# A change to a kernel

A Trainium2 kernel in raw Bass. Each change is traced through the code before it is run; then its result is given, and at the end why.

## The inputs

From the reference program:

~~~python
kernel_name = 'mk_adaln_d2_jaxref_r8_c6f0e7'
~~~

The reference program's inputs, by name, type and shape:

~~~text
L0_attn_x: float32 [1, 2048, 128]
L0_attn_delta: float32 [128, 2, 1]
L0_attn_alpha: float32 [128, 2, 1]
L0_attn_beta: float32 [128, 2, 1]
L0_attn_gamma: float32 [128, 2]
L0_attn_omega: float32 [128]
L0_ffn_norm_w: float32 [128]
L0_ffn_wq: float32 [128, 2048]
L0_ffn_keys: float32 [8, 32, 2, 128]
L0_ffn_expert_down: float32 [1024, 128]
L0_ffn_expert_up: float32 [1024, 128]
L0_c: float32 [1, 128]
L0_wmod: float32 [128, 768]
L1_attn_W_qkv: float32 [128, 384]
L1_attn_b_qkv: float32 [384]
L1_attn_ln_w: float32 [128]
L1_attn_ln_b: float32 [128]
L1_ffn_wqkv: float32 [2, 128, 1536]
L1_ffn_q_scale: float32 [2, 64]
L1_ffn_k_scale: float32 [2, 64]
L1_ffn_wo: float32 [2, 512, 128]
L1_ffn_ln_g: float32 [2, 128]
L1_ffn_ln_b: float32 [2, 128]
L1_ffn_w1: float32 [2, 128, 682]
L1_ffn_b1: float32 [2, 682]
L1_ffn_w2: float32 [2, 341, 128]
L1_ffn_b2: float32 [2, 128]
L1_c: float32 [1, 128]
L1_wmod: float32 [128, 768]
~~~

## The kernel

This version passes the check below. Parts that the changes do not touch are left out, as marked.

~~~python
from contextlib import ExitStack
import numpy as np
import concourse.bass as bass
from concourse import mybir
from concourse.alu_op_type import AluOpType as ALU
ACT = mybir.ActivationFunctionType
AX_X = mybir.AxisListType.X
F32 = mybir.dt.float32
BF16 = mybir.dt.bfloat16
P = 128
T = 2048
D = 128
TILE = 128
NT = T // TILE
CH = 512
NC = T // CH
CT = CH // TILE
EPS = 1e-5
EH, NK, TOPK = 8, 32, 16
NE = NK * NK
EB = NE // P
CAND = sum(TOPK // (i + 1) for i in range(TOPK))
SPAN = 32
LAYERS, H, DH, WIN = 2, 8, 64, 64
INNER = H * DH
QK_SCALE = 8.0
KEYS = WIN + TILE
HID = D * 4 * 2 // 3
HB = [(0, P), (P, P), (2 * P, HID - 2 * P)]
MASKED = -1e37
LOWEST = -3.0e38
def build(nc, x, delta, alpha, beta, gamma, omega, norm_w, wq, keys, e_down, e_up, c0, wmod0,
          w_qkv, b_qkv, ln_w, ln_b, wqkv, q_scale, k_scale, wo, ln_g, ln_bb, w1, b1, w2, b2,
          c1, wmod1, rotary, out):
    with ExitStack() as ctx:
        def sb(name, shape, dt=F32):
            return ctx.enter_context(nc.sbuf_tensor(name, shape, dt))
        def sem(name):
            return ctx.enter_context(nc.semaphore(name))
        PS = ctx.enter_context(nc.psum_tensor("PS", [P, 8 * CH], F32))
        def bank(b, n=CH):
            return PS[:, b * CH:b * CH + n]
        arena = sb("arena", [P, 9 * NE])
        def carve(start, *shape):
            n = int(np.prod(shape))
            v = arena[:, start:start + n]
            return v.rearrange("p (a b) -> p a b", a=shape[0]) if len(shape) == 2 else v
        x_tok = sb("x_tok", [P, NT, D])
# ... lines 49 to 51 left out
        ZB = sb("ZB", [P, 1 + T])
        ident = sb("ident", [P, P])
        ident_bf = sb("ident_bf", [P, P], BF16)
# ... lines 55 to 65 left out
        rotL = sb("rotL", [P, NT, 4 * DH])
        flat = rotL[:, :, :].rearrange("p a b -> p (a b)")
# ... lines 68 to 77 left out
        wqkv_s = sb("wqkv_s", [P, LAYERS, 3 * INNER])
        wo_s = sb("wo_s", [P, LAYERS, INNER // P, D])
        w1_s = sb("w1_s", [P, LAYERS, 2 * HID])
        w2_s = sb("w2_s", [P, LAYERS, 3, D])
        b1_s = sb("b1_s", [P, LAYERS, 6])
# ... lines 83 to 95 stand in the diff
            counted.extend(made)
            return made
        ld_x, ld_mod, ld_w0, ld_w1, ld_early, ld_late = (
# ... lines 99 to 101 left out
        pool_step, dve_step = sem("pool_step"), sem("dve_step")
        CD, CA, CB, CG, CO, CN, CBQ, CBK, CLW, CLB, CC = 0, 2, 4, 6, 8, 9, 10, 11, 12, 13, 14
# ... lines 104 to 122 left out
        for l in range(LAYERS):
# ... lines 124 to 128 left out
            for j, s in enumerate((q_scale, k_scale)):
                row = s[l:l + 1, :]
# ... lines 131 to 137 left out
        xT_ps, xT_done, tr_ps, tr_done = count("xT_ps xT_done tr_ps tr_done")
        fold_ps, fold_done, rot_ready = count("fold_ps fold_done rot_ready")
        cen_ready, sq_ready, var_ready, ln_ready = count("cen_ready sq_ready var_ready ln_ready")
        rstd_ready, nrm_ready, aff_ready = count("rstd_ready nrm_ready aff_ready")
        y_ready, silu_ready, x1_done = count("y_ready silu_ready x1_done")
# ... lines 143 to 157 stand in the diff
        ysum, silu_s = carve(2 * CH, 2, CH), carve(4 * CH, 2, CH)
        xn = sb("xn", [P, 2, TILE])
        sims = sb("sims", [P, 2, 2 * EH * NK])
        rest = sb("rest", [P, 2 * EH, NK])
        srt = sb("srt", [P, 2 * EH, TOPK])
        cand = sb("cand", [P, EH, CAND])
        cand2 = sb("cand2", [P, EH, CAND])
# ... lines 165 to 171 stand in the diff
        q1 = sb("q1", [P, 2, TILE])
        k1 = sb("k1", [P, 2, TILE])
        v1 = sb("v1", [P, 2, D])
        sc = sb("sc", [P, 2, TILE + SPAN])
        sq2 = carve(0 * NE, 2 * INNER)
        ss = sb("ss", [P, 2 * H])
        lnss = sb("lnss", [P, 2 * H])
        rr = sb("rr", [P, 2 * H])
# ... lines 180 to 195 stand in the diff
        hh = carve(3 * CH, 3, CH)
        fin = carve(4 * NE, 2, CH)
        def turns(eng, base, ahead, step):
            looped = (NT - ahead) // 2
            with eng.Fori(0, looped) as p:
                for u in range(2):
                    step(2 * p + (base + u), u, (2 * p + u) * TILE, NT)
            for t in range(2 * looped, NT):
                step(base + t, t % 2, t * TILE, NT - 1 - t)
# ... lines 205 to 207 left out
        def plain(eng):
            eng.sem_inc(passed, 1)
        def cols_at(buf, off, n, rows=slice(0, P)):
            return buf[rows, bass.ds(off, n)]
        def place(h):
            return (h % 2) * (H // 2) + h // 2
# ... lines 214 to 219 stand in the diff
            for s in counted:
                sp.sem_inc(s, START)
            sp.dma_start(x_tok[:, :, :], x[0].rearrange("(n p) d -> p n d", p=P)).then_inc(ld_x, 16)
# ... lines 223 to 240 left out
            for c in range(NC):
                sp.wait_ge(fin_out, START + c + 1)
                sp.dma_start(o_v[:, c * CT:(c + 1) * CT, :], x_tok[:, c * CT:(c + 1) * CT, :]).then_inc(stored, 16)
# ... lines 244 to 247 left out
        def _(pool):
            n = [0]
            def step(ins):
                n[0] += 1
                ins.then_inc(pool_step, 1)
                pool.wait_ge(pool_step, n[0])
# ... lines 254 to 257 left out
            step(nc.gpsimd.memset(ema[:, :], 0.0))
            step(nc.gpsimd.affine_select(out=ident[:, :], in_=ident[:, :], compare_op=ALU.not_equal, fill=1.0,
                                         base=0, pattern=[[-1, P]], channel_multiplier=1))
            nc.gpsimd.tensor_tensor(center[:, :], center[:, :], ident[:, :], ALU.add).then_inc(const_ready, 1)
            nc.gpsimd.memset(band[:, :], 1.0)
# ... lines 263 to 273 stand in the diff
            step(nc.gpsimd.affine_select(out=own, in_=own, compare_op=ALU.is_ge, fill=0.0,
                                         base=SPAN - 1, pattern=[[-1, P]], channel_multiplier=1))
# ... lines 276 to 287 stand in the diff
                                              rscale[:, l:l + 1, :].to_broadcast([P, NT, 4 * DH]), ALU.mult)
                ins.then_inc(rot_ready, 1)
            def pair_sums(t, u, off, left):
                pool.wait_ge(sim_ready, t + (START + 1))
                for h in range(EH):
                    pool.wait_ge(kept_ready, t * EH + (START + h - 3))
                    a = sims[:, u, h * NK:(h + 1) * NK].unsqueeze(2).to_broadcast([P, NK, NK])
                    b = sims[:, u, (EH + h) * NK:(EH + h + 1) * NK].unsqueeze(1).to_broadcast([P, NK, NK])
                    nc.gpsimd.tensor_tensor(sums[:, h % 4, :].rearrange("p (a b) -> p a b", a=NK), a, b,
                                            ALU.add).then_inc(sum_ready, 1)
            turns(pool, 0, 0, pair_sums)
            pool.wait_ge(ld_late, N_LATE)
            pool.wait_ge(ld_w1, N_W1)
            pool.wait_ge(fold_ps, START + 1)
            for l in range(LAYERS):
# ... lines 303 to 315 stand in the diff
            for dst, src in small[0:EARLY]:
                act.dma_start(dst, src, allow_slow_non_contiguous=True).then_inc(ld_early, 16)
            for c in range(NC):
                act.wait_ge(xT_ps, START + c + 1)
                A.copy(XT[:, c * CH:(c + 1) * CH], bank(c)).then_inc(xT_done, 1)
# ... lines 321 to 326 left out
            def norm(k, dst, scale, bias, free=None):
# ... lines 328 to 330 left out
                for u in range(2):
                    act.wait_ge(var_ready, k + (START + u + 1))
                    act.wait_ge(nrm_ready, k + (START + u - 1))
                    A.activation(rstd[:, u, :], bank(2 + u), ACT.Ln, bias=eps_c[:, 0:1]).then_inc(ln_ready, 1)
                for u in range(2):
                    act.wait_ge(ln_ready, k + (START + u + 1))
                    A.activation(rstd[:, u, :], rstd[:, u, :], ACT.Exp, scale=-0.5).then_inc(rstd_ready, 1)
                for u in range(2):
# ... lines 339 to 341 left out
                    A.activation(dst(u), nrm[:, u, :], ACT.Identity, scale=scale, bias=bias).then_inc(aff_ready, 1)
# ... lines 343 to 345 left out
            for g in range(7):
# ... lines 347 to 349 left out
                A.copy(dst, bank(4 + g % 2).rearrange("p (a b) -> p a b", a=4)).then_inc(tr_done, 1)
            act.wait_ge(fold_ps, START + 1)
            A.copy(fold[:, :], bank(6)).then_inc(fold_done, 1)
# ... lines 353 to 385 left out
            A.copy(xn[:, 1, :], HT[:, TILE:2 * TILE]).then_inc(xn_ready, 1)
# ... lines 387 to 397 left out
            def copy_hc(t, u, off):
                act.wait_ge(qkv_ps, t + (START - 1))
                plain(act)
                A.copy(hc[:, u, :], cols_at(HT, off, TILE)).then_inc(hc_ready, 1)
            def bias_qk(t, u):
# ... lines 403 to 405 left out
                A.activation(k1[:, u, :], bank(u)[:, TILE:2 * TILE], ACT.Identity,
                             bias=cols[:, CBK:CBK + 1]).then_inc(qk_ready, 1)
            act.wait_ge(aff_ready, START + 3 * NC)
            A.copy(hc[:, 0, :], HT[:, 0:TILE]).then_inc(hc_ready, 1)
            A.copy(hc[:, 1, :], HT[:, TILE:2 * TILE]).then_inc(hc_ready, 1)
            bias_qk(0, 0)
            def band_attend(t, u, off, left):
# ... lines 413 to 418 left out
                A.copy(cols_at(HT, off, TILE), bank(4 + u, TILE)).then_inc(ctx_done, 1)
# ... lines 420 to 423 left out
            for l in range(LAYERS):
                base = NT * l
                act.wait_ge(*((za_done, START + NC * l) if l else (aff_ready, START + 5 * NC)))
                def shifted(t, u, off):
                    act.wait_ge(v2_ps, t + (START - 1))
                    plain(act)
                    A.copy(hc[0:DH, u, :], cols_at(ZA, off + 1, TILE, slice(0, DH)))
                    A.copy(hc[DH:P, u, :], cols_at(ZA, off, TILE, slice(DH, P))).then_inc(hs_ready, 1)
# ... lines 432 to 440 stand in the diff
                    act.wait_ge(lnss_ready, t + (START + 1))
                    act.wait_ge(rotq_ready, t + START)
                    act.wait_ge(rotk_ready, t + START)
# ... lines 444 to 464 stand in the diff
                inv_norms(base)
# ... lines 466 to 472 stand in the diff
                    copy_pT(t)
                    if left >= 1:
                        copy_kT(t + 1, 1 - u)
# ... lines 476 to 485 stand in the diff
                        shifted(t + 3, 1 - u, off + 3 * TILE)
                turns(act, base, 3, attend)
                chunk_pairs(act, 5 + l, lambda k, c: norm(k, lambda u: cols_at(HT, (c + u) * CH, CH),
                                                          cols[:, CLG + l:CLG + l + 1], cols[:, CLBB + l:CLBB + l + 1]))
                with act.Fori(NC * l, NC * (l + 1)) as c:
                    for b, (o, m) in enumerate(HB):
                        act.wait_ge(up_ps, c * 3 + (START + b + 1))
                        act.wait_ge(hh_ready, c * 3 + (START + b - 2))
                        A.activation(gate[0:m, b, :], PS[0:m, (5 + b % 2) * CH:(6 + b % 2) * CH], ACT.Gelu,
                                     bias=b1_s[0:m, l, 3 + b:4 + b]).then_inc(gate_ready, 1)
                if l < LAYERS - 1:
                    exp_and_ln()
            for c in range(NC):
                act.wait_ge(finT_ps, START + c + 1)
                A.copy(x_tok[:, c * CT:(c + 1) * CT, :], bank(c % 2).rearrange("p (a b) -> p a b", a=CT)).then_inc(fin_out, 1)
        @block.tensor
        def _(pe):
            def mm(o, w, m, start=True, stop=True):
                return nc.tensor.matmul(o, w, m, start=start, stop=stop)
            def add(o, w, m, start=False):
                return nc.tensor.matmul(o, w, m, start=start, stop=True, skip_group_check=True)
# ... lines 507 to 544 left out
            ins.then_inc(fold_ps, 1)
# ... lines 546 to 558 left out
            def hidden(t, u):
                pe.wait_ge(gelu_ready, t + START)
                for e in range(EB):
                    ins = mm(PS[:, 2 * CH + e * P:2 * CH + (e + 1) * P], downT[:, e * P:(e + 1) * P], xn[:, u, :])
                ins.then_inc(hid_ps, 1)
            def weights(t):
# ... lines 565 to 571 stand in the diff
                        pe.wait_ge(kept_used, t * EH + (START + EH))
                        pe.sem_inc(weightT_ps, 1)
            def experts_out(t, u):
# ... lines 575 to 593 left out
            pe.wait_ge(x2_done, START + NT)
# ... lines 595 to 609 left out
            def context(t, u):
# ... lines 611 to 615 left out
                add(o[:, 0:SPAN], v1[:, 1 - u, :], sc[:, u, TILE:TILE + SPAN]).then_inc(ctx_ps, 1)
# ... lines 617 to 625 left out
            pe.wait_ge(ctx_done, START + NT)
# ... lines 627 to 630 left out
            for l in range(LAYERS):
                base = NT * l
                def project_qk(t, u):
                    pe.wait_ge(hs_ready, t + (START + 1))
                    pe.wait_ge(qT_ready, t + START)
                    pe.wait_ge(kT_ready, t + START)
# ... lines 637 to 643 stand in the diff
                    pe.wait_ge(rotk_ready, t + (START + 1))
                    pe.wait_ge(sq2_ready, t + (START + 1))
                    for g in range(H):
                        ins = nc.tensor.transpose(PS[:, 4 * CH + g * P:4 * CH + (g + 1) * P], ra[:, g * P:(g + 1) * P], ident[:, :])
# ... lines 648 to 692 stand in the diff
                project_qk(base, 0)
                turn_qk(base)
                masked_scores(base, 0, mask0_bf)
                project_qk(base + 1, 1)
# ... lines 697 to 713 stand in the diff
                    pe.wait_ge(aff_ready, START + (6 + l) * NC)
                    hn = cols_at(HT, (c - NC * l) * CH, CH)
                    for b, (o, m) in enumerate(HB):
# ... lines 717 to 721 left out
                        mm(PS[0:m, (5 + b % 2) * CH:(6 + b % 2) * CH], w1_s[:, l, HID + o:HID + o + m], hn).then_inc(up_ps, 1)
# ... lines 723 to 735 left out
        def _(dve):
            V = nc.vector
            n = [0]
            def step(ins):
                n[0] += 1
                ins.then_inc(dve_step, 1)
                dve.wait_ge(dve_step, n[0])
# ... lines 743 to 750 left out
            for op, s, b in ((ALU.mult, 1, ALU.max), (ALU.mult, 0, None)):
                for l in range(2):
                    for j in (2, 5):
# ... lines 754 to 756 left out
                        else:
                            ins = V.tensor_tensor(mod[:, o:o + 1], mod[:, o:o + 1], sgn[:, o:o + 1], op)
# ... lines 759 to 767 left out
            def norm(k):
                for u in range(2):
                    dve.wait_ge(rstd_ready, k + (START + u + 1))
                    dve.wait_ge(aff_ready, k + (START + u - 1))
                    V.tensor_tensor(nrm[:, u, :], bank(u), rstd[:, u, :], ALU.mult).then_inc(nrm_ready, 1)
            chunk_pairs(dve, 0, lambda k, c: norm(k))
            def ema_scan(c):
# ... lines 775 to 786 left out
                V.scalar_tensor_tensor(out=ysum[:, u, :], in0=scan2[:, :], scalar=ema[:, 3:4], in1=ysum[:, u, :],
                                       op0=ALU.mult, op1=ALU.add).then_inc(y_ready, 1)
            def ema_out(c):
                dve.wait_ge(silu_ready, START + c + 1)
                xt = XT[:, c * CH:(c + 1) * CH]
                V.scalar_tensor_tensor(out=xt, in0=silu_s[:, c % 2, :], scalar=mod[:, 2:3], in1=xt,
                                       op0=ALU.mult, op1=ALU.add).then_inc(x1_done, 1)
# ... lines 794 to 798 left out
            def rms(k, c):
                norm(k)
                for u in range(2):
                    dve.wait_ge(rms_ready, c + (START + u + 1))
                    V.scalar_tensor_tensor(out=cols_at(HT, (c + u) * CH, CH), in0=h2[:, u, :], scalar=cols[:, CN:CN + 1],
# ... lines 804 to 810 stand in the diff
                dve.wait_ge(eout_ps, t + START)
                V.tensor_tensor(hidw[:, :], PS[:, 4 * CH:6 * CH], gelu_s[:, u, :], ALU.mult).then_inc(hidw_ready, 1)
            def residual(t, u, off):
                dve.wait_ge(eout_ps, t + (START + 1))
                xt = cols_at(XT, off, TILE)
                V.scalar_tensor_tensor(out=xt, in0=bank(6 + u, TILE), scalar=mod[:, 5:6], in1=xt,
                                       op0=ALU.mult, op1=ALU.add).then_inc(x2_done, 1)
            def peer(t, u, off, left, first=False):
                done = [0]
                def link(ins):
                    done[0] += 1
                    ins.then_inc(dve_step, 1)
                    dve.wait_ge(dve_step, t * PER + (before + done[0]))
                    if not first:
                        plain(dve)
                dve.wait_ge(sim_ready, t + (START + 1))
# ... lines 827 to 871 stand in the diff
            peer(0, 0, 0, NT, first=True)
            peer(1, 1, TILE, NT)
            with dve.Fori(1, NT // 2) as p:
# ... lines 875 to 882 left out
            def bias_v(t, u):
                dve.wait_ge(qkv_ps, t + (START + 1))
                dve.wait_ge(ctx_ps, t + START)
                V.tensor_tensor(v1[:, u, :], bank(6 + u, TILE), bv_b[:, :], ALU.add).then_inc(v_ready, 1)
            bias_v(0, 0)
            def band_attend(t, u, off, left):
                dve.wait_ge(score_ps, t + (START + 1))
                V.scalar_tensor_tensor(out=sc[:, u, :], in0=bank(2 + u, TILE + SPAN), scalar=1.0 / float(np.sqrt(D * SPAN)),
                                       in1=band[:, :], op0=ALU.mult, op1=ALU.mult).then_inc(score_ready, 1)
# ... lines 892 to 894 left out
            def norm_out(k, c):
                norm(k)
                for u in range(2):
                    dve.wait_ge(aff_ready, k + (START + u + 1))
                    xt = cols_at(XT, (c + u) * CH, CH)
                    V.scalar_tensor_tensor(out=xt, in0=h2[:, u, :], scalar=mod[:, 8:9], in1=xt,
                                           op0=ALU.mult, op1=ALU.add).then_inc(x3_done, 1)
            chunk_pairs(dve, 3, norm_out)
            chunk_pairs(dve, 4, lambda k, c: norm(k))
            for l in range(LAYERS):
                base = NT * l
                dve.wait_ge(rot_ready, START + l + 1)
                q4 = PS[:, 4 * CH:6 * CH].rearrange("p (j h d) -> p j h d", j=2, h=H)
# ... lines 908 to 924 stand in the diff
                    dve.wait_ge(sq2_ready, t + (START + 1))
                    V.tensor_reduce(ss[:, :], sq2[:, :].rearrange("p (g d) -> p g d", d=DH), AX_X, ALU.add).then_inc(sssum_ready, 1)
# ... lines 927 to 929 left out
                    v = ra[:, 0:INNER].rearrange("p (g d) -> p g d", d=DH)
                    V.tensor_tensor(v, v, rr[:, 0:H].unsqueeze(2).to_broadcast([P, H, DH]), ALU.mult).then_inc(rotq_ready, 1)
                def copy_qT(t):
# ... lines 933 to 971 stand in the diff
                turns(dve, base, 2, attend)
                def shift(k, c):
                    for u in range(2):
                        off = (c + u) * CH
                        dve.wait_ge(cen_ready, k + (START + u - 1))
                        V.tensor_copy(zs[0:DH, u, :], cols_at(ZB, off + 1, CH, slice(0, DH)))
                        V.tensor_copy(zs[DH:P, u, :], cols_at(ZB, off, CH, slice(DH, P))).then_inc(zs_ready, 1)
                    norm(k)
                chunk_pairs(dve, 5 + l, shift)
                with dve.Fori(NC * l, NC * (l + 1)) as c:
                    off = (c - NC * l) * CH
                    dve.wait_ge(down_ps, c + START)
                    for b, (o, m) in enumerate(HB):
                        dve.wait_ge(gate_ready, c * 3 + (START + b + 1))
                        V.scalar_tensor_tensor(out=hh[0:m, b, :], in0=PS[0:m, (3 + b % 2) * CH:(4 + b % 2) * CH],
                                               scalar=b1_s[0:m, l, b:b + 1], in1=gate[0:m, b, :],
                                               op0=ALU.add, op1=ALU.mult).then_inc(hh_ready, 1)
                    dve.wait_ge(down_ps, c + (START + 1))
                    V.scalar_tensor_tensor(out=cols_at(ZA, off + 1, CH), in0=bank(7), scalar=cols[:, CB2 + l:CB2 + l + 1],
                                           in1=cols_at(ZB, off + 1, CH), op0=ALU.add, op1=ALU.add).then_inc(za_done, 1)
            for c in range(NC):
                dve.wait_ge(finT_ps, START + c - 1)
                V.scalar_tensor_tensor(out=fin[:, c % 2, :], in0=ZA[:, c * CH + 1:(c + 1) * CH + 1], scalar=mod[:, 11:12],
                                       in1=XT[:, c * CH:(c + 1) * CH], op0=ALU.mult, op1=ALU.add).then_inc(fin_ready, 1)
def rotary_tables():
# ... lines 997 to 1002 left out
    base = (half + f(0.4 * DH)) / f(1.4 * DH)
    power = (t - f(T // 2)) / f(WIN // 2)
    scale = np.power(base[None, :], power[:, None]).astype(f)
    scale = np.concatenate([scale, scale], -1)
# ... lines 1007 to 1027 left out
~~~

## The check

Each version is built for the chip and then run in the instruction-level simulator with its race detector on. The run must end, and the outputs must be finite and agree with the reference within bounds. A version can fail by a data race, a semaphore race, a deadlock, NaN or inf, wrong values, a read of memory that it has not written, or a refusal by the build. The simulator fills memory that was never written with NaN and refuses most reads of bytes that still belong to an earlier tile.

## Change 1, to the kernel above

~~~diff
--- before.py
+++ after.py
@@ -83,13 +83,13 @@
         rot_s = sb("rot_s", [P, NT, 4 * DH])
         rscale = sb("rscale", [P, LAYERS, 4 * DH])
         band = sb("band", [P, P + SPAN])
-        mask_bf = sb("mask_bf", [P, KEYS], BF16)
-        mask0_bf = sb("mask0_bf", [P, KEYS], BF16)
+        mask_bf = sb("mask_bf", [P, KEYS + WIN], BF16)
+        mask0_bf = sb("mask0_bf", [P, KEYS + WIN], BF16)
         sq_s = sb("sq_s", [P, 2, CH])
         rstd = sb("rstd", [P, 2, CH])
         nrm = sb("nrm", [P, 2, CH])
         h2 = sb("h2", [P, 2, CH])
-        START = 4
+        START = 8
         counted = []
         def count(names):
             made = [sem(n) for n in names.split()]
@@ -143,15 +143,15 @@
         h2sq_ready, ms_ready, rmsln_ready, rms_ready, xn_done = count("h2sq_ready ms_ready rmsln_ready rms_ready xn_done")
         xn_ready, sim_ps, sim_ready, hid_ps, gelu_ready = count("xn_ready sim_ps sim_ready hid_ps gelu_ready")
         weightT_ps, hidw_ready, eout_ps, x2_done = count("weightT_ps hidw_ready eout_ps x2_done")
-        sum_ready, kept_ready, kept_used = count("sum_ready kept_ready kept_used")
+        sum_ready, kept_ready, kept_used, thr_ready = count("sum_ready kept_ready kept_used thr_ready")
         hc_ready, qkv_ps, qk_ready, v_ready = count("hc_ready qkv_ps qk_ready v_ready")
         score_ps, score_ready, ctx_ps, ctx_done, x3_done = count("score_ps score_ready ctx_ps ctx_done x3_done")
         hs_ready, qk2_ps, v2_ps, v2_ready, sq2_ready, ss_ready = count("hs_ready qk2_ps v2_ps v2_ready sq2_ready ss_ready")
         lnss_ready, r_ready, rot1_ready, rotq_ready, rotk_ready = count("lnss_ready r_ready rot1_ready rotq_ready rotk_ready")
         ra_ready, sssum_ready, mx_ready, rinv_ready = count("ra_ready sssum_ready mx_ready rinv_ready")
         qkT_ps, qT_ready, kT_ready, sim2_ps, max_ready, p_ready = count("qkT_ps qT_ready kT_ready sim2_ps max_ready p_ready")
-        pT_ps, pT_ready, pTw_ready, pv_ps, o_ready = count("pT_ps pT_ready pTw_ready pv_ps o_ready")
-        oT_ps, oT_ready, wo_ps, zb_done = count("oT_ps oT_ready wo_ps zb_done")
+        pT_ps, pT_ready, pTo_ready, pTw_ready, pv_ps, pn_ready = count("pT_ps pT_ready pTo_ready pTw_ready pv_ps pn_ready")
+        kw_ready, vw_ready, oT_ready, wo_ps, zb_done = count("kw_ready vw_ready oT_ready wo_ps zb_done")
         zs_ready, up_ps, gate_ready, hh_ready, down_ps, za_done = count("zs_ready up_ps gate_ready hh_ready down_ps za_done")
         fin_ready, finT_ps, fin_out = count("fin_ready finT_ps fin_out")
         scan1, scan2 = carve(0, CH), carve(CH, CH)
@@ -165,7 +165,8 @@
         top = sb("top", [P, EH, TOPK])
         thr = sb("thr", [P, EH])
         sums = carve(0, 4, NE)
-        kept = carve(4 * NE, 2, NE)
+        tok = x_tok[:, :, :].rearrange("p a b -> p (a b)")
+        kept = [v[:, i * NE:(i + 1) * NE] for v, m in ((arena[:, 4 * NE:6 * NE], 2), (flat, 4), (tok, 2)) for i in range(m)]
         gelu_s = carve(6 * NE, 2, NE)
         hidw = carve(8 * NE, NE)
         hc = sb("hc", [P, 2, TILE])
@@ -180,16 +181,16 @@
         ra = carve(1 * NE, 2 * INNER)
         rb = carve(2 * NE, 2 * INNER)
         qT = sb("qT", [P, H // 2, TILE])
-        kT = sb("kT", [P, 2, H // 2, TILE])
-        v2 = sb("v2", [P, 2, INNER])
+        kT = sb("kT", [P, 2, H // 2, WIN + KEYS])
+        v2 = carve(6 * NE + 3 * H * WIN, INNER)
+        vw = sb("vw", [P, 2, INNER])
         mx = sb("mx", [P, H])
         nmx = sb("nmx", [P, H])
-        pr = sb("pr", [P, WIN + H * KEYS])
+        pr = carve(6 * NE, H // 2, 2 * KEYS)
         rsum = sb("rsum", [P, H])
         rinv = sb("rinv", [P, H])
         pT = carve(3 * NE, H, TILE)
-        pTw = carve(4 * NE, H, TILE)
-        o_s = carve(5 * NE, INNER)
+        pTw = carve(4 * NE, H // 2, TILE)
         oT = carve(5 * NE + INNER, INNER // P, TILE)
         zs = carve(3 * NE, 2, CH)
         gate = carve(0, 3, CH)
@@ -214,6 +215,8 @@
         def scores_of(h):
             o = (place(h) // 2) * CH + (place(h) % 2) * KEYS
             return PS[:, o:o + KEYS]
+        def keys_of(row, odd):
+            return row[:, 0:KEYS] if odd else row[:, WIN:WIN + KEYS]
         block = ctx.enter_context(nc.Block())
         @block.sync
         def _(sp):
@@ -263,11 +266,11 @@
             nc.gpsimd.memset(mask_bf[:, :], 0.0)
             nc.gpsimd.memset(k1[:, :, :], 0.0)
             nc.gpsimd.memset(v1[:, :, :], 0.0)
-            nc.gpsimd.memset(kT[:, 1, :, :], 0.0)
-            nc.gpsimd.memset(v2[:, 1, :], 0.0)
+            nc.gpsimd.memset(kT[:, 0, :, 0:WIN], 0.0)
+            nc.gpsimd.memset(kT[:, 0, :, KEYS:KEYS + WIN], 0.0)
+            nc.gpsimd.memset(vw[:, 0, :], 0.0)
             nc.gpsimd.memset(ZA[:, 0:1], 0.0)
-            nc.gpsimd.memset(ZB[:, 0:1], 0.0)
-            step(nc.gpsimd.memset(pr[:, 0:WIN], 0.0))
+            step(nc.gpsimd.memset(ZB[:, 0:1], 0.0))
             own = band[:, 0:P]
             step(nc.gpsimd.affine_select(out=own, in_=own, compare_op=ALU.is_ge, fill=0.0,
                                          base=0, pattern=[[1, P]], channel_multiplier=-1))
@@ -276,12 +279,15 @@
             prev = band[:, P:P + SPAN]
             step(nc.gpsimd.affine_select(out=prev, in_=prev, compare_op=ALU.is_ge, fill=0.0,
                                          base=SPAN - 1 - P, pattern=[[-1, SPAN]], channel_multiplier=1))
-            step(nc.gpsimd.affine_select(out=mask_bf[:, :], in_=mask_bf[:, :], compare_op=ALU.is_ge, fill=MASKED,
+            m, m0 = mask_bf[:, 0:KEYS], mask0_bf[:, 0:KEYS]
+            step(nc.gpsimd.affine_select(out=m, in_=m, compare_op=ALU.is_ge, fill=MASKED,
                                          base=WIN, pattern=[[-1, KEYS]], channel_multiplier=1))
-            step(nc.gpsimd.affine_select(out=mask_bf[:, :], in_=mask_bf[:, :], compare_op=ALU.is_ge, fill=MASKED,
+            step(nc.gpsimd.affine_select(out=m, in_=m, compare_op=ALU.is_ge, fill=MASKED,
                                          base=0, pattern=[[1, KEYS]], channel_multiplier=-1))
-            step(nc.gpsimd.affine_select(out=mask0_bf[:, :], in_=mask_bf[:, :], compare_op=ALU.is_ge, fill=MASKED,
+            step(nc.gpsimd.affine_select(out=m0, in_=m, compare_op=ALU.is_ge, fill=MASKED,
                                          base=-WIN, pattern=[[1, KEYS]], channel_multiplier=0))
+            nc.gpsimd.tensor_copy(mask_bf[:, KEYS:KEYS + WIN], mask_bf[:, 0:WIN])
+            nc.gpsimd.tensor_copy(mask0_bf[:, KEYS:KEYS + WIN], mask0_bf[:, 0:WIN])
             nc.gpsimd.tensor_copy(ident_bf[:, :], ident[:, :]).then_inc(masks_ready, 1)
             def rotary_table(l):
                 ins = nc.gpsimd.tensor_tensor(rotL[:, :, :], rot_s[:, :, :],
@@ -303,13 +309,34 @@
                 if l:
                     pool.wait_ge(rot1_ready, START + NT * l)
                 rotary_table(l)
-                def scale_k(t, u, off, left):
+                def scale_k(t):
                     pool.wait_ge(ra_ready, t + (START + 1))
                     pool.wait_ge(r_ready, t + (START + 1))
                     v = ra[:, INNER:2 * INNER].rearrange("p (g d) -> p g d", d=DH)
                     nc.gpsimd.tensor_tensor(v, v, rr[:, H:2 * H].unsqueeze(2).to_broadcast([P, H, DH]),
                                             ALU.mult).then_inc(rotk_ready, 1)
-                turns(pool, NT * l, 0, scale_k)
+                def keep_window(t, u):
+                    pool.wait_ge(kT_ready, t + (START + 1))
+                    plain(pool)
+                    nc.gpsimd.tensor_copy(kT[0:DH, 1 - u, :, KEYS:KEYS + WIN], kT[0:DH, u, :, TILE:KEYS])
+                    nc.gpsimd.tensor_copy(kT[DH:P, 1 - u, :, 0:WIN], kT[DH:P, u, :, TILE:KEYS]).then_inc(kw_ready, 1)
+                def keep_values(t, u):
+                    pool.wait_ge(v2_ready, t + (START + 1))
+                    plain(pool)
+                    nc.gpsimd.tensor_copy(vw[0:WIN, 1 - u, :], v2[WIN:P, :])
+                    nc.gpsimd.tensor_copy(vw[WIN:P, 1 - u, :], v2[WIN:P, :]).then_inc(vw_ready, 1)
+                base = NT * l
+                scale_k(base)
+                keep_window(base, 0)
+                scale_k(base + 1)
+                keep_values(base, 0)
+                def attend(t, u, off, left):
+                    if left >= 1:
+                        keep_window(t + 1, 1 - u)
+                        keep_values(t + 1, 1 - u)
+                    if left >= 2:
+                        scale_k(t + 2)
+                turns(pool, base, 2, attend)
         @block.scalar
         def _(act):
             A = nc.scalar
@@ -432,9 +459,10 @@
                 def squares(t):
                     act.wait_ge(rot1_ready, t + (START + 1))
                     A.activation(sq2[:, :], PS[:, 4 * CH:6 * CH], ACT.Square).then_inc(sq2_ready, 1)
-                def copy_v(t, u):
+                def copy_v(t):
                     act.wait_ge(v2_ps, t + (START + 1))
-                    A.copy(v2[:, u, :], bank(6)).then_inc(v2_ready, 1)
+                    act.wait_ge(vw_ready, t + START)
+                    A.copy(v2[:, :], bank(6)).then_inc(v2_ready, 1)
                 def inv_norms(t):
                     act.wait_ge(ss_ready, t + (START + 1))
                     A.activation(lnss[:, :], ss[:, :], ACT.Ln).then_inc(lnss_ready, 1)
@@ -444,21 +472,20 @@
                     A.activation(rr[:, :], lnss[:, :], ACT.Exp, scale=-0.5).then_inc(r_ready, 1)
                 def copy_kT(t, u):
                     act.wait_ge(qkT_ps, t + (START + 1))
-                    A.copy(kT[:, u, :, :], bank(5).rearrange("p (a b) -> p a b", a=H // 2)).then_inc(kT_ready, 1)
+                    A.copy(kT[:, u, :, WIN:KEYS], bank(5).rearrange("p (a b) -> p a b", a=H // 2)).then_inc(kT_ready, 1)
                 def exps(t):
-                    act.wait_ge(max_ready, t + (START + 1))
-                    for h in range(H):
-                        ins = A.activation(pr[:, WIN + h * KEYS:WIN + (h + 1) * KEYS], scores_of(h), ACT.Exp,
-                                           scale=QK_SCALE, bias=nmx[:, place(h):place(h) + 1],
-                                           accum_out=rsum[:, h:h + 1])
-                        if h % 4 == 3:
-                            ins.then_inc(p_ready, 1)
+                    for j in range(2):
+                        act.wait_ge(max_ready, 2 * t + (START + j + 1))
+                        for h in range(j, H, 2):
+                            ins = A.activation(pr[:, h // 2, j * KEYS:(j + 1) * KEYS], scores_of(h), ACT.Exp, scale=QK_SCALE, bias=nmx[:, place(h):place(h) + 1],
+                                               accum_out=rsum[:, place(h):place(h) + 1])
+                        ins.then_inc(p_ready, 1)
                 def copy_pT(t):
-                    act.wait_ge(pT_ps, t + (START + 1))
-                    A.copy(pT[:, :, :], PS[:, 0:2 * CH].rearrange("p (a b) -> p a b", a=H)).then_inc(pT_ready, 1)
+                    act.wait_ge(pT_ps, 3 * t + (START + 1))
+                    A.copy(pT[:, 0:H // 2, :], bank(0).rearrange("p (a b) -> p a b", b=TILE)).then_inc(pT_ready, 1)
                 def copy_oT(t):
-                    act.wait_ge(oT_ps, t + (START + 1))
-                    A.copy(oT[:, :, :], bank(7).rearrange("p (a b) -> p a b", a=INNER // P)).then_inc(oT_ready, 1)
+                    act.wait_ge(pv_ps, t + (START + 1))
+                    A.copy(oT[:, :, :], bank(6).rearrange("p (a b) -> p a b", a=INNER // P)).then_inc(oT_ready, 1)
                 shifted(base, 0, 0)
                 shifted(base + 1, 1, TILE)
                 squares(base)
@@ -466,7 +493,7 @@
                 copy_kT(base, 0)
                 exps(base)
                 squares(base + 1)
-                copy_v(base, 0)
+                copy_v(base)
                 inv_norms(base + 1)
                 shifted(base + 2, 0, 2 * TILE)
                 def attend(t, u, off, left):
@@ -476,10 +503,10 @@
                     copy_oT(t)
                     if left >= 1:
                         exps(t + 1)
+                    if left >= 1:
+                        copy_v(t + 1)
                     if left >= 2:
                         squares(t + 2)
-                    if left >= 1:
-                        copy_v(t + 1, 1 - u)
                     if left >= 2:
                         inv_norms(t + 2)
                     if left >= 3:
@@ -565,7 +592,7 @@
                 for h in range(EH):
                     pe.wait_ge(kept_ready, t * EH + (START + h + 1))
                     for e in range(EB):
-                        ins = add(PS[:, 4 * CH + e * P:4 * CH + (e + 1) * P], kept[:, h % 2, e * P:(e + 1) * P],
+                        ins = add(PS[:, 4 * CH + e * P:4 * CH + (e + 1) * P], kept[h][:, e * P:(e + 1) * P],
                                   ident[:, :], start=(h == 0 and e % 4 == 0))
                     ins.then_inc(kept_used, 1)
                     if h == EH - 1:
@@ -637,7 +664,7 @@
                     mm(bank(4), hc[:, u, :], wqkv_s[:, l, 0:INNER])
                     mm(bank(5), hc[:, u, :], wqkv_s[:, l, INNER:2 * INNER]).then_inc(qk2_ps, 1)
                 def project_v(t, u):
-                    pe.wait_ge(o_ready, t + START)
+                    pe.wait_ge(oT_ready, t + START)
                     mm(bank(6), hc[:, u, :], wqkv_s[:, l, 2 * INNER:3 * INNER]).then_inc(v2_ps, 1)
                 def turn_qk(t):
                     pe.wait_ge(rotq_ready, t + (START + 1))
@@ -648,45 +675,47 @@
                     ins.then_inc(qkT_ps, 1)
                 def masked_scores(t, u, m):
                     pe.wait_ge(pT_ready, t + START)
+                    pe.wait_ge(pTo_ready, t + START)
                     pe.wait_ge(pTw_ready, t + START)
                     for h in range(H):
-                        add(scores_of(h), ident_bf[:, :], m[:, :], start=(place(h) % 2 == 0))
+                        add(scores_of(h), ident_bf[:, :], keys_of(m, h % 2), start=(place(h) % 2 == 0))
                     pe.wait_ge(qT_ready, t + (START + 1))
                     pe.wait_ge(kT_ready, t + (START + 1))
-                    for h in range(H):
-                        rows = slice(DH * (h % 2), DH * (h % 2) + DH)
-                        add(scores_of(h)[:, 0:WIN], qT[rows, h // 2, :], kT[rows, 1 - u, h // 2, WIN:TILE])
-                        ins = add(scores_of(h)[:, WIN:KEYS], qT[rows, h // 2, :], kT[rows, u, h // 2, :])
-                    ins.then_inc(sim2_ps, 1)
+                    pe.wait_ge(kw_ready, t + START)
+                    for j in range(2):
+                        for h in range(j, H, 2):
+                            rows = slice(DH * j, DH * j + DH)
+                            ins = add(scores_of(h), qT[rows, h // 2, :], keys_of(kT[rows, u, h // 2, :], j))
+                        ins.then_inc(sim2_ps, 1)
                 def turn_p(t):
-                    for h in range(H):
-                        if h % 4 == 0:
-                            pe.wait_ge(p_ready, 2 * t + (START + h // 4 + 1))
-                            if h == 0:
-                                pe.wait_ge(p_ready, 2 * t + (START + 2))
-                        o = WIN + h * KEYS
-                        nc.tensor.transpose(PS[:, h * P:(h + 1) * P], pr[:, o + WIN:o + KEYS], ident[:, :])
-                        ins = nc.tensor.transpose(PS[:, 2 * CH + h * P:2 * CH + (h + 1) * P], pr[:, o - WIN:o + WIN], ident[:, :])
-                    ins.then_inc(pT_ps, 1)
+                    for j in range(3):
+                        if j < 2:
+                            pe.wait_ge(pn_ready, 2 * t + (START + j + 1))
+                        for g in range(H // 2):
+                            o = (0, TILE + 2 * WIN, TILE)[j]
+                            ins = nc.tensor.transpose(bank(j)[:, g * P:(g + 1) * P], pr[:, g, o:o + P], ident[:, :])
+                        ins.then_inc(pT_ps, 1)
                 def weigh_v(t, u):
-                    pe.wait_ge(pT_ready, t + (START + 1))
+                    pe.wait_ge(v2_ready, t + (START + 1))
+                    pe.wait_ge(vw_ready, t + START)
+                    for j in range(2):
+                        pe.wait_ge((pT_ready, pTo_ready)[j], t + (START + 1))
+                        for g in range(H // 2):
+                            h = 2 * g + j
+                            add(bank(6)[DH * j:DH * j + DH, g * P:(g + 1) * P], v2[:, h * DH:(h + 1) * DH],
+                                pT[:, (H // 2) * j + g, :], start=(g == 0))
                     pe.wait_ge(pTw_ready, t + (START + 1))
-                    pe.wait_ge(v2_ready, t + (START + 1))
-                    for h in range(H):
-                        o = bank(6)[:, h * DH:(h + 1) * DH]
-                        add(o, pT[:, h, :], v2[:, u, h * DH:(h + 1) * DH], start=(h == 0))
-                    for h in range(H):
-                        o = bank(6)[:, h * DH:(h + 1) * DH]
-                        ins = add(o, pTw[WIN:P, h, :], v2[WIN:P, 1 - u, h * DH:(h + 1) * DH])
+                    plain(pe)
+                    for j in range(2):
+                        rows = slice(WIN * j, WIN * j + WIN)
+                        for g in range(H // 2):
+                            h = 2 * g + j
+                            ins = add(bank(6)[DH * j:DH * j + DH, g * P:(g + 1) * P], vw[rows, u, h * DH:(h + 1) * DH],
+                                      pTw[rows, g, :])
                     ins.then_inc(pv_ps, 1)
-                def turn_o(t):
-                    pe.wait_ge(o_ready, t + (START + 1))
-                    pe.wait_ge(zb_done, t + START)
-                    for g in range(INNER // P):
-                        ins = nc.tensor.transpose(bank(7)[:, g * P:(g + 1) * P], o_s[:, g * P:(g + 1) * P], ident[:, :])
-                    ins.then_inc(oT_ps, 1)
                 def project_o(t):
                     pe.wait_ge(oT_ready, t + (START + 1))
+                    pe.wait_ge(zb_done, t + START)
                     for g in range(INNER // P):
                         ins = mm(bank(7, TILE), wo_s[:, l, g, :], oT[:, g, :], g == 0, g == INNER // P - 1)
                     ins.then_inc(wo_ps, 1)
@@ -697,17 +726,15 @@
                 project_v(base, 0)
                 def attend(t, u, off, left):
                     turn_p(t)
+                    weigh_v(t, u)
                     if left >= 1:
                         turn_qk(t + 1)
-                    weigh_v(t, u)
-                    if left >= 1:
                         masked_scores(t + 1, 1 - u, mask_bf)
-                    turn_o(t)
                     if left >= 2:
                         project_qk(t + 2, u)
+                    project_o(t)
                     if left >= 1:
                         project_v(t + 1, 1 - u)
-                    project_o(t)
                 turns(pe, base, 2, attend)
                 chunk_pairs(pe, 5 + l, lambda k, c: norm(k, lambda u: zs[:, u, :], (zs_ready, c + NC * l)))
                 with pe.Fori(NC * l, NC * (l + 1)) as c:
@@ -804,7 +831,7 @@
                                            in1=rstd[:, u, :], op0=ALU.mult, op1=ALU.mult).then_inc(xn_done, 1)
             chunk_pairs(dve, 1, rms)
             before = n[0]
-            PER = 8
+            PER = 13
             def hidden_weights(t, u):
                 dve.wait_ge(weightT_ps, t + (START + 1))
                 dve.wait_ge(gelu_ready, t + (START + 1))
@@ -827,45 +854,52 @@
                 if not first:
                     plain(dve)
                 s = sims[:, u, :].rearrange("p (g k) -> p g k", k=NK)
-                G = range(2 * EH)
-                for g in G:
-                    ins = V.max(srt[:, g, 0:8], s[:, g, :])
-                link(ins)
-                for g in G:
-                    ins = V.match_replace(out=rest[:, g, :], in_to_replace=srt[:, g, 0:8], in_values=s[:, g, :],
-                                          imm_value=LOWEST)
-                link(ins)
-                for g in G:
-                    ins = V.max(srt[:, g, 8:16], rest[:, g, :])
-                link(ins)
+                def stages(n, *ops):
+                    due = [None, None]
+                    for i, op in enumerate(ops):
+                        for lot in range(2):
+                            if due[lot] is not None:
+                                dve.wait_ge(dve_step, t * PER + (before + due[lot]))
+                                if not first:
+                                    plain(dve)
+                            for g in range(lot * n // 2, (lot + 1) * n // 2):
+                                ins = op(g)
+                            done[0] += 1
+                            ins.then_inc(dve_step, 1)
+                            due[lot] = done[0]
+                    dve.wait_ge(dve_step, t * PER + (before + done[0]))
+                    if not first:
+                        plain(dve)
+                stages(2 * EH,
+                       lambda g: V.max(srt[:, g, 0:8], s[:, g, :]),
+                       lambda g: V.match_replace(out=rest[:, g, :], in_to_replace=srt[:, g, 0:8], in_values=s[:, g, :],
+                                                 imm_value=LOWEST),
+                       lambda g: V.max(srt[:, g, 8:16], rest[:, g, :]))
                 A, B = srt[:, 0:EH, :], srt[:, EH:2 * EH, :]
                 o = 0
                 for i in range(5):
                     m = TOPK // (i + 1)
                     V.tensor_tensor(cand[:, :, o:o + m], A[:, :, i:i + 1].to_broadcast([P, EH, m]), B[:, :, 0:m], ALU.add)
                     o += m
-                for i in range(5, 8):
-                    V.tensor_tensor(cand[:, :, o:o + 2], A[:, :, i:i + 1].to_broadcast([P, EH, 2]), B[:, :, 0:2], ALU.add)
-                    o += 2
+                V.tensor_tensor(cand[:, :, o:o + 6].rearrange("p h (i j) -> p h i j", j=2),
+                                A[:, :, 5:8].unsqueeze(3).to_broadcast([P, EH, 3, 2]),
+                                B[:, :, 0:2].unsqueeze(2).to_broadcast([P, EH, 3, 2]), ALU.add)
+                o += 6
                 link(V.tensor_tensor(cand[:, :, o:CAND], A[:, :, 8:16], B[:, :, 0:1].to_broadcast([P, EH, 8]), ALU.add))
-                for h in range(EH):
-                    ins = V.max(top[:, h, 0:8], cand[:, h, :])
-                link(ins)
-                for h in range(EH):
-                    ins = V.match_replace(out=cand2[:, h, :], in_to_replace=top[:, h, 0:8], in_values=cand[:, h, :],
-                                          imm_value=LOWEST)
-                link(ins)
-                for h in range(EH):
-                    ins = V.max(top[:, h, 8:16], cand2[:, h, :])
-                link(ins)
-                link(V.tensor_scalar(thr[:, :], top[:, :, TOPK - 1], 0.0, None, ALU.max))
+                stages(EH,
+                       lambda h: V.max(top[:, h, 0:8], cand[:, h, :]),
+                       lambda h: V.match_replace(out=cand2[:, h, :], in_to_replace=top[:, h, 0:8], in_values=cand[:, h, :],
+                                                 imm_value=LOWEST),
+                       lambda h: V.max(top[:, h, 8:16], cand2[:, h, :]))
+                V.tensor_scalar(thr[:, :], top[:, :, TOPK - 1], 0.0, None, ALU.max).then_inc(thr_ready, 1)
                 assert done[0] == PER
                 if not first:
                     hidden_weights(t - 1, 1 - u)
+                dve.wait_ge(thr_ready, t + (START + 1))
                 for h in range(EH):
                     dve.wait_ge(sum_ready, t * EH + (START + h + 1))
-                    dve.wait_ge(kept_used, t * EH + (START + h - 1))
-                    V.scalar_tensor_tensor(out=kept[:, h % 2, :], in0=sums[:, h % 4, :], scalar=thr[:, h:h + 1],
+                    dve.wait_ge(kept_used, t * EH + (START + h + 1 - EH))
+                    V.scalar_tensor_tensor(out=kept[h], in0=sums[:, h % 4, :], scalar=thr[:, h:h + 1],
                                            in1=sums[:, h % 4, :], op0=ALU.is_ge, op1=ALU.mult).then_inc(kept_ready, 1)
                 if not first:
                     residual(t - 1, 1 - u, off - TILE)
@@ -908,17 +942,20 @@
                 a4 = ra[:, :].rearrange("p (j h d) -> p j h d", j=2, h=H)
                 b4 = rb[:, :].rearrange("p (j h d) -> p j h d", j=2, h=H)
                 hd = DH // 2
-                def rotate(t, nt):
-                    dve.wait_ge(qk2_ps, t + (START + 1))
-                    dve.wait_ge(qkT_ps, t + START)
+                def rotate(t, nt, halves=(0, 1)):
+                    if 0 in halves:
+                        dve.wait_ge(qk2_ps, t + (START + 1))
+                        dve.wait_ge(qkT_ps, t + START)
                     tab = rotL[:, bass.ds(nt, 1), :].rearrange("p a (s j d) -> p (a s) j d", s=2, j=2)
-                    for j in range(2):
+                    for j in halves:
                         V.tensor_tensor(a4[:, j], q4[:, j], tab[:, 0, j:j + 1, :].to_broadcast([P, H, DH]), ALU.mult)
                         V.tensor_tensor(b4[:, j, :, 0:hd], q4[:, j, :, hd:DH],
                                         tab[:, 1, j:j + 1, 0:hd].to_broadcast([P, H, hd]), ALU.mult)
                         ins = V.tensor_tensor(b4[:, j, :, hd:DH], q4[:, j, :, 0:hd],
                                               tab[:, 1, j:j + 1, hd:DH].to_broadcast([P, H, hd]), ALU.mult)
-                    ins.then_inc(rot1_ready, 1)
+                    if 1 in halves:
+                        ins.then_inc(rot1_ready, 1)
+                def add_parts(t):
                     dve.wait_ge(rot1_ready, t + (START + 1))
                     V.tensor_tensor(ra[:, :], ra[:, :], rb[:, :], ALU.add).then_inc(ra_ready, 1)
                 def scale_q(t):
@@ -933,39 +970,55 @@
                     dve.wait_ge(qkT_ps, t + (START + 1))
                     V.tensor_copy(qT[:, :, :], bank(4).rearrange("p (a b) -> p a b", a=H // 2)).then_inc(qT_ready, 1)
                 def maxima(t):
-                    dve.wait_ge(sim2_ps, t + (START + 1))
-                    s = PS[:, 0:4 * CH].rearrange("p (b c) -> p b c", c=CH)[:, :, 0:2 * KEYS].rearrange("p b (e k) -> p b e k", k=KEYS)
-                    V.tensor_reduce(mx[:, :].rearrange("p (b e) -> p b e", e=2), s, AX_X, ALU.max).then_inc(mx_ready, 1)
-                    dve.wait_ge(mx_ready, t + (START + 1))
-                    V.tensor_scalar(nmx[:, :], mx[:, :], -QK_SCALE, None, ALU.mult).then_inc(max_ready, 1)
-                def copy_pTw(t):
-                    dve.wait_ge(pT_ps, t + (START + 1))
-                    V.tensor_copy(pTw[WIN:P, :, :], PS[WIN:P, 2 * CH:4 * CH].rearrange("p (a b) -> p a b", a=H)).then_inc(pTw_ready, 1)
-                def normalise(t):
-                    dve.wait_ge(p_ready, 2 * t + (START + 2))
-                    V.reciprocal(rinv[:, :], rsum[:, :]).then_inc(rinv_ready, 1)
-                    dve.wait_ge(rinv_ready, t + (START + 1))
-                    dve.wait_ge(pv_ps, t + (START + 1))
-                    V.tensor_tensor(o_s[:, :].rearrange("p (h d) -> p h d", d=DH), bank(6).rearrange("p (h d) -> p h d", d=DH),
-                                    rinv[:, :].unsqueeze(2).to_broadcast([P, H, DH]), ALU.mult).then_inc(o_ready, 1)
+                    for j in range(2):
+                        dve.wait_ge(sim2_ps, 2 * t + (START + j + 1))
+                        s = PS[:, 2 * j * CH:(2 * j + 2) * CH].rearrange("p (b c) -> p b c", c=CH)[:, :, 0:2 * KEYS]
+                        V.tensor_reduce(mx[:, 4 * j:4 * j + 4].rearrange("p (b e) -> p b e", e=2),
+                                        s.rearrange("p b (e k) -> p b e k", k=KEYS), AX_X, ALU.max).then_inc(mx_ready, 1)
+                        dve.wait_ge(mx_ready, 2 * t + (START + j + 1))
+                        V.tensor_scalar(nmx[:, 4 * j:4 * j + 4], mx[:, 4 * j:4 * j + 4], -QK_SCALE, None,
+                                        ALU.mult).then_inc(max_ready, 1)
+                def copy_pT(t):
+                    dve.wait_ge(pT_ps, 3 * t + (START + 2))
+                    V.tensor_copy(pT[:, H // 2:H, :], bank(1).rearrange("p (a b) -> p a b", b=TILE)).then_inc(pTo_ready, 1)
+                    dve.wait_ge(pT_ps, 3 * t + (START + 3))
+                    V.tensor_copy(pTw[:, :, :], bank(2).rearrange("p (a b) -> p a b", b=TILE)).then_inc(pTw_ready, 1)
+                def normalise(t, j):
+                    dve.wait_ge(p_ready, 2 * t + (START + j + 1))
+                    V.reciprocal(rinv[:, 4 * j:4 * j + 4], rsum[:, 4 * j:4 * j + 4]).then_inc(rinv_ready, 1)
+                    dve.wait_ge(rinv_ready, 2 * t + (START + j + 1))
+                    for h in range(j, H, 2):
+                        p_h = pr[:, h // 2, j * KEYS:(j + 1) * KEYS]
+                        ins = V.tensor_scalar(p_h, p_h, rinv[:, place(h):place(h) + 1], None, ALU.mult)
+                    ins.then_inc(pn_ready, 1)
                 def residual(t, off):
                     dve.wait_ge(wo_ps, t + (START + 1))
                     V.tensor_tensor(cols_at(ZB, off + 1, TILE), bank(7, TILE), cols_at(ZA, off + 1, TILE), ALU.add).then_inc(zb_done, 1)
                 rotate(base, 0)
+                add_parts(base)
                 scale_q(base)
                 copy_qT(base)
                 maxima(base)
+                normalise(base, 0)
                 rotate(base + 1, 1)
+                normalise(base, 1)
+                add_parts(base + 1)
                 scale_q(base + 1)
                 def attend(t, u, off, left):
-                    copy_pTw(t)
+                    copy_pT(t)
                     if left >= 1:
                         copy_qT(t + 1)
-                    normalise(t)
-                    if left >= 1:
                         maxima(t + 1)
                     if left >= 2:
-                        rotate(t + 2, t + (2 - base))
+                        rotate(t + 2, t + (2 - base), (0,))
+                    if left >= 1:
+                        normalise(t + 1, 0)
+                    if left >= 2:
+                        rotate(t + 2, t + (2 - base), (1,))
+                    if left >= 1:
+                        normalise(t + 1, 1)
+                    if left >= 2:
+                        add_parts(t + 2)
                     residual(t, off)
                     if left >= 2:
                         scale_q(t + 2)
~~~

### Trace

Step 1, the diff in order.
- Masks widen to 256 columns (KEYS = 192, WIN = 64). START goes 4 to 8. thr_ready, pTo_ready, pn_ready, kw_ready and vw_ready are added. o_ready and oT_ps go.
- kept: eight NE-wide slots instead of two. Slots 0-1 are arena 4NE..6NE, 2-5 are `flat` (rotL), 6-7 are x_tok.
- kT has width 256. v2 is one arena slot, vw is new with two slots. pr and pTw are arena carves.
- keys_of picks an even or odd layout. Pool memsets and masks follow it.
- Pool gains keep_window and keep_values.
- ACT: exps in two halves, copy_pT on bank 0, copy_oT from bank 6.
- PE: kept[h], split scores, turn_p into banks 0-2, transposed weigh_v, no turn_o.
- DVE: PER 13, stages in lots, 4-D cand add, kept waits, split rotate/maxima/normalise.

Step 2, masks and keys. Odd heads read columns 0:192, previous then own. Even heads read 64:256, own then previous. The copy `mask_bf[:, KEYS:KEYS+WIN]` from `[:, 0:WIN]` matches, and its source was stepped. keep_window takes kT columns 128:192, the last 64 own keys, into 192:256 for rows 0:64 and 0:64 for rows 64:128. At tile 0, slot 0's windows are zeros from the memset. At tile 16 they hold finite data of tile 15 under mask0. Consistent.

Step 3, pr. Even head g: own at 0:128, previous at 128:192. Odd: previous at 192:256, own at 256:384. turn_p offsets are 0, 256, 128, so the third transpose gives even previous in rows 0:64 and odd previous in rows 64:128. weigh_v uses the same rows of vw and pTw, and keep_values fills both halves of vw. The layout is right.

Step 4, PSUM. place(h) puts even heads in banks 0-1 and odd heads in 2-3. Transposes into banks 0 and 1 wait for pn_ready 2t+1 and 2t+2. Bank 2 comes after the second, so the odd exps have finished reading it. In bank 6, j = 0 writes partitions 0:64 and j = 1 writes 64:128. `start=(g == 0)` clears only the quadrants written, as the Trainium skill's PSUM page states, so neither half wipes the other.

Step 5, do reused attention buffers race? v2(t+1) is written after v2_ps(t+1), which follows oT_ready(t) and hence pv_ps(t). It also waits for vw_ready. The write of vw[1-u] for tile t follows v2_ready(t), so pv_ps(t-1). The write of kT[u] follows qkT_ps(t), which PE completes after masked_scores(t-1), itself behind kw_ready. pr(t+1) follows max_ready(t+1), behind masked_scores(t+1), which waited pT, pTo and pTw. DVE reads rsum(t) before maxima(t+1). All are ordered.

Step 6, deadlock? turns(…, 2, …) loops t = 0..13, then t = 14 with left 1 and t = 15 with left 0. Pool makes 16 each of scale_k, keep_window and keep_values. PE at attend(1) needs scale_k(2), behind keep_values(1), so v2_ready(1). That comes from project_v(1) at the end of PE's attend(0), which needs oT_ready(0), already given by ACT before exps(1). DVE's rotate(2, half 0) needs project_qk(2), issued before project_o(0). normalise(1) needs exps(1), which needs only maxima(1). No cycle is found.

Step 7, DVE counts. stages gives 3·2 = 6, the link 1, the second stages 6: 13 = PER. The kept wait for t = 0, h = 0 is START - 7 = 1, which the initial 8 meets. The candidate offset before the six-wide add is 16+8+5+4+3 = 36; the add has three free dims and equal shapes. thr_ready guards the scalar.

Step 8, space. pr leaves its own 6400 bytes. kT adds 4096, the masks add 256, and v2's 4096 is replaced by vw's. The total shrinks. Arena: pr 6144..7680, v2 7680..8192, pTw 4096..4608, oT 5632..6144. These do not meet each other; gelu_s at 6NE is dead by then.

Step 9, who else uses kept's new homes? x_tok (2048 columns = 2 NE) is read for transposes at the start and written only at the final output. `flat` is rotL, 16·256 = 4096 columns = 4 NE, so kept[2] to kept[5] cover all of it. Its earlier contents are guarded by fold_ps, on which sims depend. Its next writer is Pool, `tensor_tensor(rotL[:, :, :], rot_s…)` in rotary_table(0). Is that write after the last uses of kept?

Step 10, Pool's side. The last trip is pair_sums(15), h = 7, with `kept_ready` >= 15·8 + START + 7 - 3 = START + 124. That says kept 0..3 of tile 15 have been written. Then come `pool.wait_ge(ld_late, N_LATE)`, ld_w1, `fold_ps, START + 1`, then `for l`, where at l = 0 `if l:` skips the rot1_ready wait. rotary_table(0) starts. The hunk numbering shows line 302 (`for l`) is followed at once by 303 (`if l:`), so no wait hides there.

Step 11, the other sides. DVE writes kept[4] and kept[5] of tile 15 with increments START+125 and START+126, which Pool does not await. PE's weights(15) reads kept[2..5] and increments kept_used, which Pool never awaits. The sum slot is no help: the h = 7 sum reuses slot 3, guarded only by kept 3. rotary_table(0) is thus unordered with DVE writes and PE reads of the same bytes. Before the change kept lay in arena 4NE..6NE, apart from rotL, so no wait was needed; the diff adds none.

Step 12, could the loads order it? The lines that issue the late loads on SP are left out. An order would need ld_late or ld_w1 to be gated on kept_used or x2_done. The weight and table destinations seen have their own buffers and need no such gate, but this is not shown. The overlap in time may be small, since Pool's sums are slow, yet slow timing orders nothing.

Step 13, weighing. Attention layout, counts, banks and space hold. The one fault found is rotL rewritten by Pool while tile 15's kept slots in it may still be written by DVE and read by PE. The forecast is a data race reported at the end of the expert phase, with a possible pass only if an unseen DMA gate orders it.

Verdict before the run: it fails with a data race (chance of passing: 20 in 100).

### Result

The version failed with a data race.

~~~text
RaceCondition: Single-core race (core 0)
WRITE(rotL) without proper synchronization with prior op READ(rotL) which is PE instruction #1333, but this WRITE is only synchronized with PE instructions through #1300.
Prior Instruction I-2139 :  PE Matmult wait:S[kept_ready]>=131 out=[dt.float32@PS_set+2048:[[4096, 128], [1, 128]]] in=[dt.float32@ident_set:[[128, 128], [1, 128]], dt.float32@rotL_set:[[4096, 128], [1, 128]]] start_tensor_calc=False stop_tensor_calc=True tile_size=(128, 128) tile_position=(0, 0) 
Current Instruction I-323 :  PL TensorTensor wait:S[fold_ps]>=9 out=[dt.float32@rotL_set:[[4096, 128], [1, 4096]]] in=[dt.float32@rot_s_set:[[4096, 128], [1, 4096]], dt.float32@rscale_set:[[512, 128], [0, 16], [1, 256]]] op=AluOpType.mult  update:S[rot_ready]++1
~~~

## Trying a fix

Step 11 found it. The Matmult's `kept_ready`>=131 is START + 15·8 + 3, so it reads kept[2] of tile 15 in `rotL`. Pool's TensorTensor I-323 has only `fold_ps`>=9, START + 1. Before rotary_table(0), Pool must await the last `kept_used`, START + NT * EH.

~~~diff
--- before.py
+++ after.py
@@ -306,4 +306,5 @@
             pool.wait_ge(ld_w1, N_W1)
             pool.wait_ge(fold_ps, START + 1)
+            pool.wait_ge(kept_used, START + NT * EH)
             for l in range(LAYERS):
                 if l:
~~~

`kept_used` ends at 8 + 128 = 136, after PE's last read of every slot, and each read itself followed DVE's write through `kept_ready`. Both sides of the overlap are thus ordered before `rotL` is rewritten. Pool has issued all its sums by then, so PE and DVE can finish tile 15 and no cycle forms. No later increment of `kept_used` exists. The remaining risk is a second fault in the rewritten attention phase, whose code the first run had not cleared. Chance of passing: 82 in 100.

The patched version failed with a data race.

~~~text
RaceCondition: Serialization hazard (Pool instruction with Q7 core 0 reading SBUF partitions 64-79 then Pool instruction with Q7 core 4 reading SBUF partitions 64-79): the earlier instruction is Pool instruction #162 and engine Pool is only synchronized with Pool instructions through #160 when the current instruction issues; two Q7 cores both reading, or both writing, the same 16 SBUF partitions at the same time can corrupt data and hang the Pool engine (seen on trn2 hardware). Make the Pool engine wait for the earlier instruction's completion before it issues the current one.
Earlier instruction:
I-331 :  PL TensorCopy out=[dt.float32@kT_set+132096:[[2048, 64], [256, 4], [1, 64]]] in=[dt.float32@kT_set+131200:[[2048, 64], [256, 4], [1, 64]]]  update:S[kw_ready]++1
Current instruction:
[cut]
~~~

### A second try, on top of the first

The first fault is gone; one it hid now shows. Earlier I-331 reads `kT_set+131200` = 64·2048 + 128 and updates `kw_ready`: the second copy of keep_window(base, 0), reading from partition 64, so core 0 serves 64-79. The current instruction is cut; in printed order it is scale_k(base + 1), whose core 4 reads 64-79. Its `ra_ready` and `r_ready` waits do not cover the copy. The change put half-partition copies among full ones. The slip recurs at keep_values(base, 0) after scale_k(base + 1), at scale_k(t + 2) after keep_values(t + 1), and at rotary_table(1) after layer 0's last keep_values. Moving keep_values(base, 0) ahead of scale_k(base + 1) gives every scale_k(t) one wait, `vw_ready` at t + START. keep_window already follows scale_k through `kT_ready`.

~~~diff
--- before.py
+++ after.py
@@ -309,7 +309,9 @@
             for l in range(LAYERS):
                 if l:
+                    pool.wait_ge(vw_ready, START + NT * l)
                     pool.wait_ge(rot1_ready, START + NT * l)
                 rotary_table(l)
                 def scale_k(t):
+                    pool.wait_ge(vw_ready, t + START)
                     pool.wait_ge(ra_ready, t + (START + 1))
                     pool.wait_ge(r_ready, t + (START + 1))
@@ -330,6 +332,6 @@
                 scale_k(base)
                 keep_window(base, 0)
+                keep_values(base, 0)
                 scale_k(base + 1)
-                keep_values(base, 0)
                 def attend(t, u, off, left):
                     if left >= 1:
~~~

Before scale_k(t), t values copies have been issued, so t + START awaits exactly the last and every Pool instruction before it. Layer 1's table awaits START + 16 likewise. The copies among themselves keep core k on the same blocks, 16k and 64 + 16k. The moved keep_values(base, 0) needs `v2_ready`, which awaits `rot1_ready` of base + 1 but no `rotk_ready` of it, so no cycle forms. A further fault elsewhere in attention remains possible. Chance of passing: 80 in 100.

The patched version passed the check.

The runs confirm both cures: the `kept_used` wait removed the `rotL` report, and the last patch removed the Pool core report. The patched version was not run on a chip. The patch cures the hazard while keeping the window copies. It gives up the overlap of `scale_k` with those copies, and holds `scale_k(base + 1)` behind `v2_ready` of tile `base`. The wait in `if l:` and the moved call were not tested alone.

## Why change 1 failed

Two rules decide the case. Engines are ordered only through semaphores, as the Trainium skill's overview has it. The old `kept`, in arena 4·NE to 6·NE, shared no bytes with `rotL`, and that protected the table write. A chip could therefore add rotary values into tile 15's expert weights, because the matmul against `ident` transposes and sums the kept slots (not run).

The second rule is within Pool. The Q7 cores are counted from the operand's start partition, and two cores must not read, or both write, the same 16 partitions at once. The Trainium skill's GPSIMD page adds that one Pool instruction does not hold back the next. Before the change, this loop's Pool work was `rotary_table` and `scale_k`, each on all 128 partitions, with the same core on each block. The copies that start at `DH` or `WIN` broke that, and needed waits on both sides.

The trace in hindsight. Steps 9 to 11 decided the first fault: the alias of `flat` and `rotL`, Pool's last wait at START + 124, and no wait on `kept_used`. Recomputed values that hold: the 13 of PER, candidate offset 36, the 6400 bytes of `pr`, and the arena ranges.

Step 11 also names DVE's writes of `kept[4]` and `kept[5]`. They are unordered by the code, but the message names only the PE read; the patched version orders both through the 136.

Step 12 rested on left-out load lines. The result settles that doubt: no load gate ordered the pair. Step 9's claims about `x_tok` readers and about sims depending on `fold_ps` also rest on left-out lines. Its statement that `x_tok` is written only at the final output is not exact: `sp.dma_start(x_tok[:, :, :], ...)` fills it at the start, and the final stores read it. Neither report turns on this.

Step 5 compared the bytes of reused buffers across engines. It did not ask which Q7 core serves which partitions when full and half-partition Pool instructions follow one another, so the second fault was missed until the first was gone.

To carry over. When a buffer is moved onto bytes that another engine rewrites in a later phase, check that the rewrite is ordered after the last tile's last write and last read of those bytes, not only after the writes it happened to follow. When Pool instructions with different start partitions are put next to each other, check also that one has completed before another core takes its partitions.
